# A change to a kernel

A Trainium2 kernel in raw Bass. Each change is traced through the code before it is run; then its result is given, and at the end why.

## The inputs

From the reference program:

~~~python
kernel_name = 'mk_adaln_ffn_d1_seqx_r4_040c91'
~~~

The reference program's inputs, by name, type and shape:

~~~text
x: float32 [8, 256, 512]
cond_2048: float32 [8, 512]
L0_cond_coupling: float32 [512, 512]
L0_cond_bias: float32 [512]
L0_ffn_SU_ug: float32 [512]
L0_ffn_SU_dp: float32 [2048]
L0_ffn_Wscale_ug: float32 [4096]
L0_ffn_Wscale_dp: float32 [512]
L0_ffn_W_up: float32 [2048, 512]
L0_ffn_W_gate: float32 [2048, 512]
L0_ffn_W_down: float32 [512, 2048]
~~~

## The kernel

This version passes the check below. Parts that the changes do not touch are left out, as marked.

~~~python
from contextlib import ExitStack
import numpy as np
import concourse.bass as bass
from concourse import mybir
F32 = mybir.dt.float32
F16 = mybir.dt.float16
BF16 = mybir.dt.bfloat16
ALU = mybir.AluOpType
ACT = mybir.ActivationFunctionType
AX = mybir.AxisListType
P = 128
B = 8
T = 256
N = 512
INTER = 2048
KT = N // P
IT = INTER // P
SW = KT * B
HW = SW // 2
DT = 0.01
EPSILON = 0.08
ALPHA = 0.7
BETA = 0.8
CLAMP = 20.0
S = 64.0
A = [DT / 2, DT / 2, DT, DT / 6]
P_SHIFT = ALPHA / BETA
_E, _Z = EPSILON * DT, EPSILON * BETA * DT
P_SELF = -_Z + _Z ** 2 / 2 - _Z ** 3 / 6 + _Z ** 4 / 24
P_FROM = [_E / 6 * (1 - _Z + _Z ** 2 / 2 - _Z ** 3 / 4), _E / 6 * (2 - _Z + _Z ** 2 / 2),
          _E / 6 * (2 - _Z), _E / 6]
AQ = [A[3], A[0], A[1], A[2]]
BASE = [float(np.float32(AQ[0] / a)) for a in A[:3]]
BASE_EXCESS = BASE[0] + 2 * BASE[1] + 2 * BASE[2] - 1
assert float(np.float32(BASE_EXCESS)) == BASE_EXCESS
BODY_STEPS = 2
SLOTS = 4 * BODY_STEPS
ROWS = 256
RT = ROWS // P
CHUNK_STEPS = ROWS // B
CHUNKS = T // CHUNK_STEPS
BODIES = CHUNK_STEPS // BODY_STEPS
assert BODIES == IT
GU_SHARE = [4, 4, 3, 3, 3, 3, 4, 0]
DOWN_SLOTS = [2, 3, 4, 5, 7, 7]
FILL_SLOTS = [0, 1, 6, 7]
assert sum(GU_SHARE) == 2 * 3 * KT
FP16_TOP = 1024.0
V_BIAS, V_SUUG, V_WUP, V_WGATE, V_SUDP, V_COLS = 0, 4, 8, 24, 40, 56
def build(nc, x_state, x_rows, cond, coupling, w_up, w_gate, w_down, vectors, ws_down, hadamard,
          identity, out):
    with ExitStack() as ctx:
        def sb(name, shape, dt=F32):
            return ctx.enter_context(nc.sbuf_tensor(name, shape, dt))
        def sem(name):
            return ctx.enter_context(nc.semaphore(name))
        raw = sb("raw", [P, IT * N])
# ... lines 58 to 71 left out
        ones = sb("ones", [1, P])
        wsd_row = sb("wsd_row", [1, N])
        wsd_all = sb("wsd_all", [P, N])
# ... lines 75 to 84 left out
        uscale = sb("uscale", [P, IT])
# ... lines 86 to 101 left out
        p_raw = sb("p_raw", [P, SW])
# ... lines 103 to 105 left out
        p_part = sb("p_part", [P, 5, SW])
        p_acc = sb("p_acc", [P, 4, SW])
# ... lines 108 to 112 left out
        sil = sb("sil", [P, ROWS])
        hid = sb("hid", [P, ROWS])
        hid_hi = sb("hid_hi", [P, ROWS], BF16)
        hid_lo = sb("hid_lo", [P, ROWS], BF16)
        x_res = sb("x_res", [P, RT, N])
        y_sb = sb("y_sb", [P, RT, N])
        rec = ctx.enter_context(nc.psum_tensor("rec", [P, 3 * 512], F32))
# ... lines 120 to 123 left out
        def halves(ap):
            return ap.rearrange("p (h c) -> p h c", h=2)
        def half(ap, x):
            return ap[:, x * HW:(x + 1) * HW]
        ps_gate, ps_up, ps_had, ps_y0, ps_y1 = [
            ctx.enter_context(nc.psum_tensor(n, [P, 512], F32))
            for n in ("ps_gate", "ps_up", "ps_had", "ps_y0", "ps_y1")]
        ps_y = [ps_y0, ps_y1]
        vec_in, had_in, ident_in, cond_in, drive_in, wsd_in = [
            sem(n) for n in ("vec_in", "had_in", "ident_in", "cond_in", "drive_in", "wsd_in")]
        raw_in, raw_free, peaks_found, peaks_turned, top_found, top_spread, scale_set, \
            unscale_set, w_hi_split, w_lo_split = [
                sem(n) for n in ("raw_in", "raw_free", "peaks_found", "peaks_turned", "top_found",
                                 "top_spread", "scale_set", "unscale_set", "w_hi_split",
                                 "w_lo_split")]
        fly_add, fly_sub, wd_rotated, wd_copied, d_unscale_set, d_scale_set, wd_hi_split, \
            wd_lo_split = [
                sem(n) for n in ("fly_add", "fly_sub", "wd_rotated", "wd_copied", "d_unscale_set",
                                 "d_scale_set", "wd_hi_split", "wd_lo_split")]
        c_hi_split, c_lo_split, ones_set, wsd_spread, wsd_set, had_set, drive_set, scales_step, \
            table_warm, bias_set = [
                sem(n) for n in ("c_hi_split", "c_lo_split", "ones_set", "wsd_spread", "wsd_set",
                                 "had_set", "drive_set", "scales_step", "table_warm",
                                 "bias_set")]
        def sem_set(name, *shape):
            if not shape:
                return sem(name)
            return [sem_set(f"{name}_{i}", *shape[1:]) for i in range(shape[0])]
# ... lines 152 to 154 left out
        sq_ready, fq_ready, bpush_ready, bfull_ready, ppart_ready, pacc_ready, push_ready = [
            sem_set(n, 4) for n in ("sq_ready", "fq_ready", "bpush_ready", "bfull_ready",
                                    "ppart_ready", "pacc_ready", "push_ready")]
        pdecay_ready, pdrive_ready, pmove_ready, pnext_ready = [
            sem_set(n, 3) for n in ("pdecay_ready", "pdrive_ready", "pmove_ready", "pnext_ready")]
        rclip_ready, acc1_ready, acc2_ready, accpush_ready, pself_ready, praw_ready, p_ready, \
            qhi_ready, qlo_ready = [
                sem(n) for n in ("rclip_ready", "acc1_ready", "acc2_ready", "accpush_ready",
                                 "pself_ready", "praw_ready", "p_ready", "qhi_ready",
                                 "qlo_ready")]
        had_done, xhi_ready, xlo_ready, y_copied, y_scaled, y_ready, x_in, out_done = [
            sem(n) for n in ("had_done", "xhi_ready", "xlo_ready", "y_copied",
                             "y_scaled", "y_ready", "x_in", "out_done")]
        gate_done, up_done, sil_ready, hid_ready, hidhi_ready, hidlo_ready, down_done = [
            sem(n) for n in ("gate_done", "up_done", "sil_ready", "hid_ready",
                             "hidhi_ready", "hidlo_ready", "down_done")]
        block = ctx.enter_context(nc.Block())
        def step_counts(eng, n):
            counts = [n * BODY_STEPS + k + 1 for k in range(BODY_STEPS)]
            return counts if isinstance(n, int) else [eng.snap(c) for c in counts]
        def run_bodies(eng, body, idle=None, peeled=False):
            def chunk(c, recur):
                one = isinstance(c, int) and c == 1
                body(c, 0, c * BODIES, recur, True, not one, not one)
                body(c, 1, c * BODIES + 1, recur, False, True, not one)
                body(c, 2, c * BODIES + 2, recur, False, True, True)
                with eng.Fori(3, BODIES) as j:
                    body(c, j, c * BODIES + j, recur, False, True, True)
            if peeled:
                body(0, None, 0, True, False, False, False, first=True)
            with eng.Fori(int(peeled), BODIES) as n:
                body(0, None, n, True, False, False, False)
            chunk(1, True)
            with eng.Fori(2, CHUNKS) as c:
                chunk(c, True)
            if idle:
                idle()
            chunk(CHUNKS, False)
            c = CHUNKS + 1
            body(c, 0, c * BODIES, False, False, True, True)
            body(c, 1, c * BODIES + 1, False, False, False, True)
            body(c, 2, c * BODIES + 2, False, False, False, False)
        @block.sync
        def _(sp):
# ... lines 199 to 204 left out
            sp.dma_start(ident[:, :], identity).then_inc(ident_in, 16)
            sp.dma_start(wsd_row[:, :], ws_down).then_inc(wsd_in, 16)
            for i, w in enumerate((w_up, w_gate)):
                sp.wait_ge(raw_free, i + 1)
# ... lines 209 to 213 left out
            def chunk_io(h, first):
                if not first:
                    sp.wait_ge(out_done, 16 * h)
                sp.dma_start(x_res[:, :, :],
                             x_rows[bass.ds(h * RT * P, RT * P), :].rearrange("(a p) n -> p a n", p=P)
                             ).then_inc(x_in, 16)
                sp.wait_ge(y_ready, RT * h + RT)
                sp.dma_start(out[bass.ds(h * RT * P, RT * P), :].rearrange("(a p) n -> p a n", p=P),
                             y_sb[:, :, :]).then_inc(out_done, 16)
            chunk_io(0, True)
            with sp.Fori(1, CHUNKS) as h:
                chunk_io(h, False)
            sp.wait_ge(out_done, 16 * CHUNKS)
        @block.scalar
        def _(act):
            act.wait_ge(ones_set, 2)
            act.activation(warm[:, :], warm[:, :], ACT.Silu).then_inc(table_warm, 1)
            for i, hi in enumerate((wu_hi, wg_hi)):
                act.wait_ge(scale_set, i + 1)
                act.activation(hi[:, :], raw[:, :], ACT.Identity,
                               scale=wscale[:, i:i + 1]).then_inc(w_hi_split, 1)
            for i in range(IT):
                act.wait_ge(wd_rotated, i + 1)
                act.activation(raw[:, i * N:(i + 1) * N], [ps_gate, ps_up][i % 2][:, :],
                               ACT.Copy).then_inc(wd_copied, 1)
            act.wait_ge(d_scale_set, 1)
            for i in range(IT):
                act.activation(wd_hi[:, i * N:(i + 1) * N], raw[:, i * N:(i + 1) * N], ACT.Identity,
                               scale=dscale[:, i:i + 1]).then_inc(wd_hi_split, 1)
            act.wait_ge(wsd_spread, 1)
            act.activation(wsd_all[:, :], ps_had[:, :], ACT.Copy).then_inc(wsd_set, 1)
            def q_high(now, at):
                act.wait_ge(rclip_ready, now)
                act.activation(q_parts[:, bass.ds(at, SW)], r_clip[:, :], ACT.Copy,
                               scale=AQ[0] / S).then_inc(qhi_ready, 1)
            def stage(s, now, at):
                i = s % 4
                for x in range(2):
                    act.wait_ge(r_ready[i][x], now)
                    act.activation(t_parts[:, 2 * x:2 * x + 2, 0, :],
                                   half(r[:, i, :], x).rearrange("p (k b) -> p k b", b=B),
                                   ACT.Tanh, scale=AQ[i] / S).then_inc(thi_ready[i][x], 1)
                for x in range(2):
                    act.activation(half(t_full[:, :], x), half(r[:, i, :], x), ACT.Tanh,
                                   scale=AQ[i] / S).then_inc(tfull_ready[i][x], 1)
                c = A[i] * EPSILON
                src = r[:, i, :]
                if i == 0:
                    act.wait_ge(rclip_ready, now)
                    src = r_clip[:, :]
                if i < 3:
                    act.activation(p_drive[:, i, :], src, ACT.Copy,
                                   scale=c * AQ[i]).then_inc(pdrive_ready[i], 1)
                    if i:
                        act.wait_ge(pnext_ready[i], now)
                    else:
                        act.wait_ge(p_ready, now)
                    act.activation(p_decay[:, i, :], p[:, i, :], ACT.Copy,
                                   scale=c * BETA).then_inc(pdecay_ready[i], 1)
                act.activation(p_part[:, i, :], src, ACT.Copy,
                               scale=P_FROM[i] * AQ[i]).then_inc(ppart_ready[i], 1)
                if i == 0:
                    act.activation(p_part[:, 4, :], p[:, 0, :], ACT.Copy,
                                   scale=P_SELF).then_inc(pself_ready, 1)
                if i == 1:
                    act.wait_ge(push_ready[0], now)
                    q_high(now, at)
            def ffn(c, j, n, s, had, gate, down):
                if down and s == 0:
                    act.wait_ge(hid_ready, n - 17)
                    act.wait_ge(down_done, n - 18)
                    act.activation(hid_hi[:, :], hid[:, :], ACT.Copy).then_inc(hidhi_ready, 1)
                if gate and s == 6:
                    act.wait_ge(gate_done, n - 16)
                    act.wait_ge(hid_ready, n - 17)
                    act.activation(sil[:, :], ps_gate[:, 0:ROWS], ACT.Silu,
                                   scale=gscale[:, bass.ds((n - 17) % IT, 1)]).then_inc(sil_ready, 1)
                if had and s in (2, 3):
                    x = s - 2
                    act.wait_ge(had_done, 2 * (c - 1) + x + 1)
                    act.activation(xh_hi_f[:, bass.ds((c - 1) % 2 * (KT * ROWS) + x * 2 * ROWS,
                                                      2 * ROWS)],
                                   ps_had[:, :], ACT.Copy).then_inc(xhi_ready, 1)
                if isinstance(j, int) and j == 2 and s in (0, 2) and not (isinstance(c, int) and c == 1):
                    a = s // 2
                    act.wait_ge(down_done, (c - 1) * BODIES)
                    act.wait_ge(x_in, 16 * (c - 1))
                    act.activation(y_sb[:, a, :], ps_y[a][:, :], ACT.Copy).then_inc(y_copied, 1)
            def body(c, j, n, recur, had, gate, down):
                if recur:
                    now = step_counts(act, n)
                    at = [(c_ - 1) * 2 * SW for c_ in now]
                for s_ in range(SLOTS):
                    if recur:
                        stage(s_, now[s_ // 4], at[s_ // 4])
                    ffn(c, j, n, s_, had, gate, down)
            run_bodies(act, body, lambda: q_high(T + 1, T * 2 * SW))
        @block.tensor
        def _(pe):
            pe.wait_ge(ident_in, 16)
            pe.wait_ge(ones_set, 1)
            for i in range(2):
                pe.wait_ge(peaks_found, i + 1)
                pe.transpose(ps_had[0:1, 0:P], peak[:, i:i + 1], ident[:, :]).then_inc(peaks_turned, 1)
                pe.wait_ge(top_found, i + 1)
                pe.matmul(ps_had[:, 0:1], ones[:, :], top[:, 2 * i + 1:2 * i + 2],
                          start=True, stop=True).then_inc(top_spread, 1)
            pe.wait_ge(had_in, 16)
            pe.wait_ge(fly_add, 4)
            pe.wait_ge(fly_sub, 4)
            for i in range(IT):
                if i >= 2:
                    pe.wait_ge(wd_copied, i - 1)
                pe.matmul([ps_gate, ps_up][i % 2][:, :], h128[:, :], raw[:, i * N:(i + 1) * N],
                          start=True, stop=True).then_inc(wd_rotated, 1)
            pe.wait_ge(wsd_in, 16)
            pe.wait_ge(unscale_set, 2)
            pe.matmul(ps_had[:, :], ones[:, :], wsd_row[:, :], start=True, stop=True).then_inc(wsd_spread, 1)
            pe.wait_ge(wsd_set, 1)
            pe.wait_ge(had_set, 1)
            pe.wait_ge(c_lo_split, 1)
            pe.wait_ge(wd_lo_split, IT)
            def couple(w, x, m, moving, first=False, last=False):
                for a in m:
                    o = (a % 2) * B
                    for kt in (2 * x, 2 * x + 1):
                        done = pe.matmul(
                            prod[a // 2][:, 0:moving, o:o + B], w[:, kt, a * P:(a + 1) * P],
                            t_parts[:, kt, 0:moving, :], start=(first and a % 2 == 0 and kt == 0),
                            stop=(last and a % 2 == 1 and kt == KT - 1), skip_group_check=True)
                return done
            def stage(s, now):
                i = s % 4
                pe.wait_ge(thi_ready[i][0], now)
                couple(c_lo, 0, (0, 1), 1, first=True)
                pe.wait_ge(thi_ready[i][1], now)
                couple(c_lo, 0, (2, 3), 1, first=True)
                couple(c_lo, 1, (0, 1, 2, 3), 1)
                pe.wait_ge(tlo_ready[i][0], now)
                couple(c_hi, 0, (0, 1, 2, 3), 2)
                pe.wait_ge(tlo_ready[i][1], now)
                for h in range(2):
                    couple(c_hi, 1, (2 * h, 2 * h + 1), 2, last=True).then_inc(prod_ready[i][h], 1)
            def rotate(c, x, had_at):
                if x == 0:
                    pe.wait_ge(qlo_ready, c * CHUNK_STEPS + 1)
                    pe.wait_ge(wsd_set, 1)
                if x or not (isinstance(c, int) and c == 1):
                    pe.wait_ge(xlo_ready, 2 * (c - 1) + x)
                base = q_parts[:, bass.ds(had_at, CHUNK_STEPS * 2 * SW)].rearrange(
                    "p (t a k b) -> p t a k b", a=2, k=KT, b=B)
                for o in range(2):
                    for kt in range(KT):
                        sign = bin((2 * x + o) & kt).count("1") % 2
                        for part in range(2):
                            last = pe.matmul(ps_had[:, o * ROWS:(o + 1) * ROWS].rearrange(
# ... lines 370 to 374 left out
                                             skip_group_check=True)
                last.then_inc(had_done, 1)
            def ffn(c, j, n, s, had, gate, down, tile, rows_at, down_tile, had_at):
                if had and s == 2:
                    rotate(c, 0, had_at)
                if gate:
                    for m in range(sum(GU_SHARE[:s]), sum(GU_SHARE[:s + 1])):
                        side, kt, x = m // 12, m // 3 % 4, m % 3
                        a, b = ((0, 0), (1, 0), (0, 1))[x]
                        w = ((wg_hi, wg_lo), (wu_hi, wu_lo))[side][a]
                        bank, ready = ((ps_gate, gate_done), (ps_up, up_done))[side]
                        xs = (xh_hi_f, xh_lo_f)[b]
                        if m == 0:
                            pe.wait_ge(sil_ready, n - 17)
                        if m == 12:
                            pe.wait_ge(hid_ready, n - 17)
                        if isinstance(j, int) and j == 1 and m in (0, 6):
                            pe.wait_ge(xhi_ready, 2 * (c - 1) + 1 + m // 6)
                            pe.wait_ge(xlo_ready, 2 * (c - 1) + 1 + m // 6)
                        last = pe.matmul(bank[:, 0:ROWS],
                                         w[:, kt * INTER:(kt + 1) * INTER][:, bass.ds(tile, P)],
                                         xs[:, bass.ds(rows_at + kt * ROWS, ROWS)],
                                         start=(kt == 0 and x == 0), stop=(kt == 3 and x == 2))
                        if m % 12 == 11:
                            last.then_inc(ready, 1)
                for m in range(6):
                    if not down or DOWN_SLOTS[m] != s:
                        continue
                    a, x = m // 3, m % 3
                    if m == 0:
                        pe.wait_ge(hidhi_ready, n - 17)
                        pe.wait_ge(hidlo_ready, n - 17)
                    first = isinstance(j, int) and j == 2
                    end = isinstance(j, int) and j == 1
                    if first and x == 0 and not (isinstance(c, int) and c == 1):
                        pe.wait_ge(y_copied, RT * (c - 2) + a + 1)
                    last = pe.matmul(ps_y[a][:, :], (hid_hi, hid_hi, hid_lo)[x][:, a * P:(a + 1) * P],
                                     (wd_hi, wd_lo, wd_hi)[x][:, bass.ds(down_tile, N)],
                                     start=(first and x == 0), stop=(end and x == 2),
                                     skip_group_check=True)
                    if m == 5:
                        last.then_inc(down_done, 1)
                if had and s == 2:
                    rotate(c, 1, had_at)
            def keep_clock():
                pe.matmul(ps_had[:, 0:2 * P], had_p[:, 0, :],
                          had_p[:, 0:2, :].rearrange("p k n -> p (k n)"), start=True, stop=True)
            def body(c, j, n, recur, had, gate, down):
                fixed = isinstance(n, int)
                hold = (lambda v: v) if fixed else pe.snap
                now = step_counts(pe, n) if recur else None
                tile = hold((n - 17) % IT * P) if gate else None
                rows_at = hold((n - 17) // BODIES % 2 * (KT * ROWS)) if gate else None
                down_tile = hold((n - 18) % IT * N) if down else None
                had_at = ((c - 1) * CHUNK_STEPS + 1) * 2 * SW if had else None
                if had and not isinstance(c, int):
                    had_at = pe.snap(had_at)
                for s_ in range(SLOTS):
                    if recur:
                        stage(s_, now[s_ // 4])
                    ffn(c, j, n, s_, had, gate, down, tile, rows_at, down_tile, had_at)
                    if recur and gate and s_ in FILL_SLOTS:
                        keep_clock()
            run_bodies(pe, body)
        @block.vector
        def _(dve):
            dve.memset(ones[:, :], 1.0).then_inc(ones_set, 1)
            dve.memset(warm[:, :], 0.0).then_inc(ones_set, 1)
            dve.wait_ge(raw_in, 16)
            c_hi_f, c_lo_f = [c[:, :, :].rearrange("p k n -> p (k n)") for c in (c_hi, c_lo)]
            dve.tensor_scalar(c_hi_f, c_raw, S, None, ALU.mult).then_inc(c_hi_split, 1)
            dve.wait_ge(c_hi_split, 1)
            dve.scalar_tensor_tensor(out=c_lo_f, in0=c_raw, scalar=S, in1=c_hi_f, op0=ALU.mult,
# ... lines 448 to 456 left out
            for kt in range(KT):
                dve.tensor_scalar(drive_v[:, :, kt, :], drive_v[:, :, kt, :],
                                  bias[:, kt:kt + 1], S, ALU.add,
                                  ALU.mult).then_inc(drive_set, 1)
            dve.wait_ge(had_in, 16)
            for kt in range(KT):
# ... lines 463 to 466 left out
            for i, (hi, lo) in enumerate(((wu_hi, wu_lo), (wg_hi, wg_lo))):
                dve.wait_ge(raw_in, 32 + 16 * i)
                dve.tensor_reduce(peak[:, i:i + 1], raw[:, :], AX.X, ALU.max,
                                  apply_absolute_value=True).then_inc(peaks_found, 1)
                dve.wait_ge(peaks_turned, i + 1)
                dve.tensor_reduce(top[:, 2 * i:2 * i + 1], ps_had[0:1, 0:P], AX.X,
                                  ALU.max).then_inc(scales_step, 1)
                dve.wait_ge(scales_step, 2 * i + 1)
                dve.tensor_scalar(top[:, 2 * i + 1:2 * i + 2], top[:, 2 * i:2 * i + 1],
                                  1.0 / FP16_TOP, 1e-30, ALU.mult, ALU.max).then_inc(top_found, 1)
                dve.wait_ge(top_spread, i + 1)
                dve.tensor_copy(unscale[:, i:i + 1], ps_had[:, 0:1]).then_inc(unscale_set, 1)
                dve.wait_ge(unscale_set, i + 1)
                dve.reciprocal(wscale[:, i:i + 1], unscale[:, i:i + 1]).then_inc(scale_set, 1)
                dve.wait_ge(w_hi_split, i + 1)
# ... lines 482 to 489 left out
            for lv in range(4):
# ... lines 491 to 493 left out
                dv = dst[:, :].rearrange("p (g a w) -> p g a w", a=2, w=w)
                if lv:
                    dve.wait_ge(fly_add, lv)
                    dve.wait_ge(fly_sub, lv)
                dve.tensor_tensor(dv[:, :, 0, :], sv[:, :, 0, :], sv[:, :, 1, :],
                                  ALU.add).then_inc(fly_add, 1)
            dve.wait_ge(wd_copied, IT)
            dve.tensor_reduce(dpeak[:, :], raw[:, :].rearrange("p (i n) -> p i n", n=N), AX.X,
                              ALU.max, apply_absolute_value=True).then_inc(scales_step, 1)
            dve.wait_ge(scales_step, 5)
            dve.tensor_scalar(dunscale[:, :], dpeak[:, :], 1.0 / FP16_TOP, 1e-30, ALU.mult,
                              ALU.max).then_inc(d_unscale_set, 1)
            dve.wait_ge(d_unscale_set, 1)
            dve.reciprocal(dscale[:, :], dunscale[:, :]).then_inc(d_scale_set, 1)
            root = float(N) ** -0.5
            dve.tensor_scalar(gscale[:, :], vec[:, V_WGATE:V_WGATE + IT], unscale[:, 1:2], root,
                              ALU.mult, ALU.mult)
            dve.tensor_scalar(utmp[:, 0, :], vec[:, V_WUP:V_WUP + IT], unscale[:, 0:1],
                              root * float(INTER) ** -0.5, ALU.mult, ALU.mult).then_inc(scales_step, 1)
            dve.wait_ge(scales_step, 6)
            dve.tensor_tensor(utmp[:, 1, :], utmp[:, 0, :], vec[:, V_SUDP:V_SUDP + IT],
                              ALU.mult).then_inc(scales_step, 1)
            dve.wait_ge(scales_step, 7)
            dve.tensor_tensor(uscale[:, :], utmp[:, 1, :], dunscale[:, :],
                              ALU.mult).then_inc(scales_step, 1)
            for i in range(IT):
                dve.wait_ge(wd_hi_split, i + 1)
                dve.scalar_tensor_tensor(out=wd_lo[:, i * N:(i + 1) * N],
                                         in0=raw[:, i * N:(i + 1) * N], scalar=dscale[:, i:i + 1],
# ... lines 523 to 526 left out
            for x in range(2):
                dve.tensor_scalar(half(r[:, 0, :], x), half(q_cond[:, :], x), S / AQ[0], None,
                                  ALU.mult).then_inc(r_ready[0][x], 1)
            def t_low(i, x, now):
                dve.wait_ge(tfull_ready[i][x], now)
                dve.tensor_tensor(t_parts[:, 2 * x:2 * x + 2, 1, :],
                                  half(t_full[:, :], x).rearrange("p (k b) -> p k b", b=B),
                                  t_parts[:, 2 * x:2 * x + 2, 0, :],
                                  ALU.subtract).then_inc(tlo_ready[i][x], 1)
            def clip(now, first):
                bound = CLAMP * S / AQ[0]
                dve.wait_ge(r_ready[0][1], now)
                if first:
                    step = dve.tensor_scalar(r_clip[:, :], r[:, 0, :], 1.0, None, ALU.mult)
                else:
                    step = dve.tensor_scalar(r_clip[:, :], r[:, 0, :], bound, -bound, ALU.min,
                                             ALU.max)
                step.then_inc(rclip_ready, 1)
            def q_low(now, at):
                dve.wait_ge(qhi_ready, now)
                dve.scalar_tensor_tensor(out=q_parts[:, bass.ds(at + SW, SW)], in0=r_clip[:, :],
                                         scalar=AQ[0] / S, in1=q_parts[:, bass.ds(at, SW)],
                                         op0=ALU.mult, op1=ALU.subtract).then_inc(qlo_ready, 1)
            def stage(s, now, at, first):
                i = s % 4
                src = r_clip[:, :] if i == 0 else r[:, i, :]
                def square():
                    if i:
                        dve.wait_ge(r_ready[i][1], now)
                    else:
                        dve.wait_ge(rclip_ready, now)
                    dve.scalar_tensor_tensor(out=q_sq[:, i, :], in0=src,
                                             scalar=-(AQ[i] / S) ** 2 / 3, in1=src, op0=ALU.mult,
                                             op1=ALU.mult).then_inc(sq_ready[i], 1)
                def cubic():
                    dve.wait_ge(sq_ready[i], now)
                    dve.scalar_tensor_tensor(out=fq[:, i, :], in0=q_sq[:, i, :], scalar=1.0,
                                             in1=src, op0=ALU.add, op1=ALU.mult).then_inc(fq_ready[i], 1)
                def rest():
                    if i < 3:
                        dve.wait_ge(push_ready[i], now)
                        in0, scale, in1 = r_clip[:, :], BASE[i], push[:, i, :]
                    else:
                        dve.wait_ge(accpush_ready, now)
                        in0, scale, in1 = r[:, 3, :], 2.0, acc_push[:, :]
                    dve.scalar_tensor_tensor(out=base_push[:, i, :], in0=in0, scalar=scale, in1=in1,
                                             op0=ALU.mult, op1=ALU.add).then_inc(bpush_ready[i], 1)
                if i == 0:
                    clip(now, first)
                    square()
                    t_low(i, 0, now)
                    cubic()
                    t_low(i, 1, now)
                    rest()
                elif i < 3:
                    square()
                    rest()
                    cubic()
                    t_low(i, 0, now)
                    t_low(i, 1, now)
                else:
                    square()
                    cubic()
                    t_low(i, 0, now)
                    t_low(i, 1, now)
                    rest()
                dve.wait_ge(fq_ready[i], now)
                dve.wait_ge(bpush_ready[i], now)
                dve.scalar_tensor_tensor(out=b_full, in0=halves(fq[:, i, :]), scalar=AQ[i],
                                         in1=halves(base_push[:, i, :]), op0=ALU.mult,
                                         op1=ALU.add).then_inc(bfull_ready[i], 1)
                if i == 1:
                    dve.scalar_tensor_tensor(out=r_acc[:, 0, :], in0=r_clip[:, :], scalar=-BASE_EXCESS,
                                             in1=r[:, 1, :], op0=ALU.mult,
                                             op1=ALU.add).then_inc(acc1_ready, 1)
                if i == 2:
                    dve.wait_ge(acc1_ready, now)
                    dve.scalar_tensor_tensor(out=r_acc[:, 1, :], in0=r[:, 2, :], scalar=2.0,
                                             in1=r_acc[:, 0, :], op0=ALU.mult,
                                             op1=ALU.add).then_inc(acc2_ready, 1)
                    q_low(now, at)
            def next_r(s, now):
                i = s % 4
                for x in range(2):
                    dve.wait_ge(prod_ready[i][x], now)
                    if x == 0:
                        dve.wait_ge(bfull_ready[i], now)
                    dve.tensor_reduce(half(r[:, (i + 1) % 4, :], x), sum_full[x], AX.X,
                                      ALU.add).then_inc(r_ready[(i + 1) % 4][x], 1)
            def rotated_low(c, x):
                at = (c - 1) % 2 * (KT * ROWS) + x * 2 * ROWS
                dve.wait_ge(xhi_ready, 2 * (c - 1) + x + 1)
                dve.tensor_tensor(xh_lo_f[:, bass.ds(at, 2 * ROWS)], ps_had[:, :],
                                  xh_hi_f[:, bass.ds(at, 2 * ROWS)],
                                  ALU.subtract).then_inc(xlo_ready, 1)
            def hidden(n):
                dve.wait_ge(hidhi_ready, n - 17)
                dve.wait_ge(hidlo_ready, n - 17)
                dve.wait_ge(sil_ready, n - 16)
                dve.wait_ge(up_done, n - 16)
                dve.scalar_tensor_tensor(out=hid[:, :], in0=ps_up[:, 0:ROWS],
                                         scalar=uscale[:, bass.ds((n - 17) % IT, 1)], in1=sil[:, :],
                                         op0=ALU.mult, op1=ALU.mult).then_inc(hid_ready, 1)
            def body(c, j, n, recur, had, gate, down, first=False):
                if recur:
                    now = step_counts(dve, n)
                    at = [(c_ - 1) * 2 * SW for c_ in now]
                    if not isinstance(n, int):
                        at = [dve.snap(a) for a in at]
                for s_ in range(SLOTS):
                    if recur:
                        stage(s_, now[s_ // 4], at[s_ // 4], first and s_ == 0)
                    if had and s_ == 3:
                        rotated_low(c, 1)
                    if gate and s_ == 7:
                        hidden(n)
                    if recur:
                        next_r(s_, now[s_ // 4])
                    if had and s_ == 2:
                        rotated_low(c, 0)
            def last_q():
                clip(T + 1, False)
                q_low(T + 1, T * 2 * SW)
            run_bodies(dve, body, last_q, peeled=True)
        @block.gpsimd
        def _(pool):
            pool.wait_ge(cond_in, 16)
            pool.tensor_scalar(p[:, 0, :], q_cond[:, :], S, -S * P_SHIFT, ALU.mult,
                               ALU.add).then_inc(p_ready, 1)
            pool.wait_ge(raw_in, 64)
            for lv in range(4):
# ... lines 658 to 661 left out
                if lv:
                    pool.wait_ge(fly_add, lv)
                    pool.wait_ge(fly_sub, lv)
                pool.tensor_tensor(dv[:, :, 1, :], sv[:, :, 0, :], sv[:, :, 1, :],
                                   ALU.subtract).then_inc(fly_sub, 1)
            pool.wait_ge(drive_set, KT)
            def wait_apart(signal, count):
                count = pool.snap(count) if not isinstance(count, int) else count
                pool.wait_ge(cond_in, 16)
                pool.wait_ge(signal, count)
            def stage(s, now, at):
                i = s % 4
                if i == 0:
                    pool.wait_ge(p_ready, now)
                    pool.tensor_tensor(push[:, 0, :], drive[:, bass.ds(at, SW)], p[:, 0, :],
                                       ALU.subtract).then_inc(push_ready[0], 1)
                if i < 3:
                    pool.wait_ge(pdrive_ready[i], now)
                    pool.wait_ge(pdecay_ready[i], now)
                    pool.tensor_tensor(p_move[:, i, :], p_drive[:, i, :], p_decay[:, i, :],
                                       ALU.subtract).then_inc(pmove_ready[i], 1)
                    pool.wait_ge(pmove_ready[i], now)
                    pool.tensor_tensor(push[:, i + 1, :], push[:, 0, :], p_move[:, i, :],
                                       ALU.subtract).then_inc(push_ready[i + 1], 1)
                if i < 2:
                    pool.tensor_tensor(p[:, i + 1, :], p[:, 0, :], p_move[:, i, :],
                                       ALU.add).then_inc(pnext_ready[i + 1], 1)
                if i == 2:
                    pool.wait_ge(push_ready[3], now)
                    pool.wait_ge(acc2_ready, now)
                    pool.tensor_tensor(acc_push[:, :], r_acc[:, 1, :], push[:, 3, :],
                                       ALU.add).then_inc(accpush_ready, 1)
                pool.wait_ge(ppart_ready[i], now)
                if i == 0:
                    pool.wait_ge(pself_ready, now)
                else:
                    pool.wait_ge(pacc_ready[i - 1], now)
                pool.tensor_tensor(p_acc[:, i, :], p_part[:, 4, :] if i == 0 else p_acc[:, i - 1, :],
                                   p_part[:, i, :], ALU.add).then_inc(pacc_ready[i], 1)
                if i == 3:
                    pool.wait_ge(pacc_ready[3], now)
                    pool.tensor_tensor(p_raw[:, :], p[:, 0, :], p_acc[:, 3, :],
                                       ALU.add).then_inc(praw_ready, 1)
                    wait_apart(praw_ready, now)
                    pool.tensor_scalar(p[:, 0, :], p_raw[:, :], (CLAMP - P_SHIFT) * S,
                                       (-CLAMP - P_SHIFT) * S, ALU.min, ALU.max).then_inc(p_ready, 1)
            def ffn(c, j, n, s, had, gate, down):
                if down and s == 1:
                    pool.wait_ge(hidhi_ready, n - 17)
                    pool.wait_ge(down_done, n - 18)
                    pool.tensor_tensor(hid_lo[:, :], hid[:, :], hid_hi[:, :],
                                       ALU.subtract).then_inc(hidlo_ready, 1)
                if isinstance(j, int) and j == 2 and s in (3, 5) and not (isinstance(c, int) and c == 1):
                    a = (s - 3) // 2
                    v = RT * (c - 2) + a + 1
                    pool.wait_ge(y_copied, v)
                    pool.tensor_tensor(y_sb[:, a, :], y_sb[:, a, :], wsd_all[:, :],
                                       ALU.mult).then_inc(y_scaled, 1)
                    pool.wait_ge(y_scaled, v)
                    pool.wait_ge(x_in, 16 * (c - 1))
                    pool.tensor_tensor(y_sb[:, a, :], y_sb[:, a, :], x_res[:, a, :],
                                       ALU.add).then_inc(y_ready, 1)
            def body(c, j, n, recur, had, gate, down):
                if recur:
                    now = step_counts(pool, n)
                    at = [(c_ - 1) * SW for c_ in now]
                for s_ in range(SLOTS):
                    if recur:
                        stage(s_, now[s_ // 4], at[s_ // 4])
                    ffn(c, j, n, s_, had, gate, down)
            run_bodies(pool, body)
def _hadamard():
    h = np.ones((1, 1), np.float32)
    while h.shape[0] < P:
        h = np.block([[h, h], [h, -h]])
    return np.ascontiguousarray(h.astype(np.float32))
def kernel(x, cond_2048, L0_cond_coupling, L0_cond_bias, L0_ffn_SU_ug, L0_ffn_SU_dp,
# ... lines 739 to 741 left out
    def columns(v):
        return np.asarray(v).reshape(-1, P).T
# ... lines 744 to 760 left out
    args = {n: nc.dram_tensor("in_" + n, a.shape, mybir.dt.from_np(a.dtype), kind="ExternalInput").ap()
            for n, a in arrays.items()}
    out = nc.dram_tensor("out_rows", (T * B, N), F32, kind="ExternalOutput").ap()
    build(nc, out=out, **args)
    res = run_bass_kernel_spmd(nc, [{"in_" + n: a for n, a in arrays.items()}], core_ids=[0])
    rows = res.results[0]["out_rows"]
    return np.ascontiguousarray(rows.reshape(T, B, N).transpose(1, 0, 2))
~~~

## The check

Each version is built for the chip and then run in the instruction-level simulator with its race detector on. The run must end, and the outputs must be finite and agree with the reference within bounds. A version can fail by a data race, a semaphore race, a deadlock, NaN or inf, wrong values, a read of memory that it has not written, or a refusal by the build. The simulator fills memory that was never written with NaN and refuses most reads of bytes that still belong to an earlier tile.

## Change 1, to the kernel above

~~~diff
--- before.py
+++ after.py
@@ -41,9 +41,9 @@
 CHUNKS = T // CHUNK_STEPS
 BODIES = CHUNK_STEPS // BODY_STEPS
 assert BODIES == IT
-GU_SHARE = [4, 4, 3, 3, 3, 3, 4, 0]
-DOWN_SLOTS = [2, 3, 4, 5, 7, 7]
-FILL_SLOTS = [0, 1, 6, 7]
+GU_SHARE = [5, 5, 5, 4, 5, 0, 0, 0]
+DOWN_SLOTS = [5, 5, 6, 6, 7, 7]
+FILL_SLOTS = [3, 5, 6, 7]
 assert sum(GU_SHARE) == 2 * 3 * KT
 FP16_TOP = 1024.0
 V_BIAS, V_SUUG, V_WUP, V_WGATE, V_SUDP, V_COLS = 0, 4, 8, 24, 40, 56
@@ -136,9 +136,9 @@
                 sem(n) for n in ("raw_in", "raw_free", "peaks_found", "peaks_turned", "top_found",
                                  "top_spread", "scale_set", "unscale_set", "w_hi_split",
                                  "w_lo_split")]
-        fly_add, fly_sub, wd_rotated, wd_copied, d_unscale_set, d_scale_set, wd_hi_split, \
+        fly_add, fly_sub, wd_rotated, wd_scaled, d_unscale_set, d_scale_set, wd_hi_split, \
             wd_lo_split = [
-                sem(n) for n in ("fly_add", "fly_sub", "wd_rotated", "wd_copied", "d_unscale_set",
+                sem(n) for n in ("fly_add", "fly_sub", "wd_rotated", "wd_scaled", "d_unscale_set",
                                  "d_scale_set", "wd_hi_split", "wd_lo_split")]
         c_hi_split, c_lo_split, ones_set, wsd_spread, wsd_set, had_set, drive_set, scales_step, \
             table_warm, bias_set = [
@@ -162,9 +162,8 @@
                 sem(n) for n in ("rclip_ready", "acc1_ready", "acc2_ready", "accpush_ready",
                                  "pself_ready", "praw_ready", "p_ready", "qhi_ready",
                                  "qlo_ready")]
-        had_done, xhi_ready, xlo_ready, y_copied, y_scaled, y_ready, x_in, out_done = [
-            sem(n) for n in ("had_done", "xhi_ready", "xlo_ready", "y_copied",
-                             "y_scaled", "y_ready", "x_in", "out_done")]
+        had_done, xhi_ready, xlo_ready, y_ready, x_in, out_done = [
+            sem(n) for n in ("had_done", "xhi_ready", "xlo_ready", "y_ready", "x_in", "out_done")]
         gate_done, up_done, sil_ready, hid_ready, hidhi_ready, hidlo_ready, down_done = [
             sem(n) for n in ("gate_done", "up_done", "sil_ready", "hid_ready",
                              "hidhi_ready", "hidlo_ready", "down_done")]
@@ -232,16 +231,12 @@
                 act.wait_ge(scale_set, i + 1)
                 act.activation(hi[:, :], raw[:, :], ACT.Identity,
                                scale=wscale[:, i:i + 1]).then_inc(w_hi_split, 1)
-            for i in range(IT):
-                act.wait_ge(wd_rotated, i + 1)
-                act.activation(raw[:, i * N:(i + 1) * N], [ps_gate, ps_up][i % 2][:, :],
-                               ACT.Copy).then_inc(wd_copied, 1)
+            act.wait_ge(wsd_spread, 1)
+            act.activation(wsd_all[:, :], ps_had[:, :], ACT.Copy).then_inc(wsd_set, 1)
             act.wait_ge(d_scale_set, 1)
             for i in range(IT):
                 act.activation(wd_hi[:, i * N:(i + 1) * N], raw[:, i * N:(i + 1) * N], ACT.Identity,
                                scale=dscale[:, i:i + 1]).then_inc(wd_hi_split, 1)
-            act.wait_ge(wsd_spread, 1)
-            act.activation(wsd_all[:, :], ps_had[:, :], ACT.Copy).then_inc(wsd_set, 1)
             def q_high(now, at):
                 act.wait_ge(rclip_ready, now)
                 act.activation(q_parts[:, bass.ds(at, SW)], r_clip[:, :], ACT.Copy,
@@ -279,11 +274,11 @@
                     act.wait_ge(push_ready[0], now)
                     q_high(now, at)
             def ffn(c, j, n, s, had, gate, down):
-                if down and s == 0:
+                if down and s == 3:
                     act.wait_ge(hid_ready, n - 17)
                     act.wait_ge(down_done, n - 18)
                     act.activation(hid_hi[:, :], hid[:, :], ACT.Copy).then_inc(hidhi_ready, 1)
-                if gate and s == 6:
+                if gate and s == 7:
                     act.wait_ge(gate_done, n - 16)
                     act.wait_ge(hid_ready, n - 17)
                     act.activation(sil[:, :], ps_gate[:, 0:ROWS], ACT.Silu,
@@ -294,11 +289,6 @@
                     act.activation(xh_hi_f[:, bass.ds((c - 1) % 2 * (KT * ROWS) + x * 2 * ROWS,
                                                       2 * ROWS)],
                                    ps_had[:, :], ACT.Copy).then_inc(xhi_ready, 1)
-                if isinstance(j, int) and j == 2 and s in (0, 2) and not (isinstance(c, int) and c == 1):
-                    a = s // 2
-                    act.wait_ge(down_done, (c - 1) * BODIES)
-                    act.wait_ge(x_in, 16 * (c - 1))
-                    act.activation(y_sb[:, a, :], ps_y[a][:, :], ACT.Copy).then_inc(y_copied, 1)
             def body(c, j, n, recur, had, gate, down):
                 if recur:
                     now = step_counts(act, n)
@@ -318,17 +308,17 @@
                 pe.wait_ge(top_found, i + 1)
                 pe.matmul(ps_had[:, 0:1], ones[:, :], top[:, 2 * i + 1:2 * i + 2],
                           start=True, stop=True).then_inc(top_spread, 1)
+            pe.wait_ge(wsd_in, 16)
+            pe.wait_ge(unscale_set, 2)
+            pe.matmul(ps_had[:, :], ones[:, :], wsd_row[:, :], start=True, stop=True).then_inc(wsd_spread, 1)
             pe.wait_ge(had_in, 16)
             pe.wait_ge(fly_add, 4)
             pe.wait_ge(fly_sub, 4)
             for i in range(IT):
                 if i >= 2:
-                    pe.wait_ge(wd_copied, i - 1)
+                    pe.wait_ge(wd_scaled, i - 1)
                 pe.matmul([ps_gate, ps_up][i % 2][:, :], h128[:, :], raw[:, i * N:(i + 1) * N],
                           start=True, stop=True).then_inc(wd_rotated, 1)
-            pe.wait_ge(wsd_in, 16)
-            pe.wait_ge(unscale_set, 2)
-            pe.matmul(ps_had[:, :], ones[:, :], wsd_row[:, :], start=True, stop=True).then_inc(wsd_spread, 1)
             pe.wait_ge(wsd_set, 1)
             pe.wait_ge(had_set, 1)
             pe.wait_ge(c_lo_split, 1)
@@ -401,13 +391,12 @@
                     if not down or DOWN_SLOTS[m] != s:
                         continue
                     a, x = m // 3, m % 3
-                    if m == 0:
-                        pe.wait_ge(hidhi_ready, n - 17)
-                        pe.wait_ge(hidlo_ready, n - 17)
+                    if x == 0:
+                        pe.wait_ge(hidlo_ready, 2 * (n - 18) + a + 1)
                     first = isinstance(j, int) and j == 2
                     end = isinstance(j, int) and j == 1
                     if first and x == 0 and not (isinstance(c, int) and c == 1):
-                        pe.wait_ge(y_copied, RT * (c - 2) + a + 1)
+                        pe.wait_ge(y_ready, RT * (c - 2) + a + 1)
                     last = pe.matmul(ps_y[a][:, :], (hid_hi, hid_hi, hid_lo)[x][:, a * P:(a + 1) * P],
                                      (wd_hi, wd_lo, wd_hi)[x][:, bass.ds(down_tile, N)],
                                      start=(first and x == 0), stop=(end and x == 2),
@@ -433,7 +422,7 @@
                     if recur:
                         stage(s_, now[s_ // 4])
                     ffn(c, j, n, s_, had, gate, down, tile, rows_at, down_tile, had_at)
-                    if recur and gate and s_ in FILL_SLOTS:
+                    if recur and gate and s_ in FILL_SLOTS and not (had and s_ == 3):
                         keep_clock()
             run_bodies(pe, body)
         @block.vector
@@ -497,7 +486,12 @@
                     dve.wait_ge(fly_sub, lv)
                 dve.tensor_tensor(dv[:, :, 0, :], sv[:, :, 0, :], sv[:, :, 1, :],
                                   ALU.add).then_inc(fly_add, 1)
-            dve.wait_ge(wd_copied, IT)
+            dve.wait_ge(wsd_set, 1)
+            for i in range(IT):
+                dve.wait_ge(wd_rotated, i + 1)
+                dve.tensor_tensor(raw[:, i * N:(i + 1) * N], [ps_gate, ps_up][i % 2][:, :],
+                                  wsd_all[:, :], ALU.mult).then_inc(wd_scaled, 1)
+            dve.wait_ge(wd_scaled, IT)
             dve.tensor_reduce(dpeak[:, :], raw[:, :].rearrange("p (i n) -> p i n", n=N), AX.X,
                               ALU.max, apply_absolute_value=True).then_inc(scales_step, 1)
             dve.wait_ge(scales_step, 5)
@@ -590,8 +584,8 @@
                     t_low(i, 0, now)
                     t_low(i, 1, now)
                     rest()
+                dve.wait_ge(bpush_ready[i], now)
                 dve.wait_ge(fq_ready[i], now)
-                dve.wait_ge(bpush_ready[i], now)
                 dve.scalar_tensor_tensor(out=b_full, in0=halves(fq[:, i, :]), scalar=AQ[i],
                                          in1=halves(base_push[:, i, :]), op0=ALU.mult,
                                          op1=ALU.add).then_inc(bfull_ready[i], 1)
@@ -620,13 +614,19 @@
                                   xh_hi_f[:, bass.ds(at, 2 * ROWS)],
                                   ALU.subtract).then_inc(xlo_ready, 1)
             def hidden(n):
-                dve.wait_ge(hidhi_ready, n - 17)
-                dve.wait_ge(hidlo_ready, n - 17)
-                dve.wait_ge(sil_ready, n - 16)
-                dve.wait_ge(up_done, n - 16)
+                done = n - 17 if isinstance(n, int) else dve.snap(n - 17)
+                if not (isinstance(n, int) and n == 18):
+                    dve.wait_ge(hidlo_ready, 2 * (n - 18))
+                dve.wait_ge(sil_ready, done)
+                dve.wait_ge(up_done, done)
                 dve.scalar_tensor_tensor(out=hid[:, :], in0=ps_up[:, 0:ROWS],
-                                         scalar=uscale[:, bass.ds((n - 17) % IT, 1)], in1=sil[:, :],
+                                         scalar=uscale[:, bass.ds((n - 18) % IT, 1)], in1=sil[:, :],
                                          op0=ALU.mult, op1=ALU.mult).then_inc(hid_ready, 1)
+            def output(c, a):
+                dve.wait_ge(down_done, (c - 1) * BODIES)
+                dve.wait_ge(x_in, 16 * (c - 1))
+                dve.tensor_tensor(y_sb[:, a, :], ps_y[a][:, :], x_res[:, a, :],
+                                  ALU.add).then_inc(y_ready, 1)
             def body(c, j, n, recur, had, gate, down, first=False):
                 if recur:
                     now = step_counts(dve, n)
@@ -638,8 +638,11 @@
                         stage(s_, now[s_ // 4], at[s_ // 4], first and s_ == 0)
                     if had and s_ == 3:
                         rotated_low(c, 1)
-                    if gate and s_ == 7:
+                    if down and s_ == 1:
                         hidden(n)
+                    if (isinstance(j, int) and j == 2 and s_ in (2, 5)
+                            and not (isinstance(c, int) and c == 1)):
+                        output(c, s_ // 3)
                     if recur:
                         next_r(s_, now[s_ // 4])
                     if had and s_ == 2:
@@ -691,44 +694,40 @@
                     pool.wait_ge(acc2_ready, now)
                     pool.tensor_tensor(acc_push[:, :], r_acc[:, 1, :], push[:, 3, :],
                                        ALU.add).then_inc(accpush_ready, 1)
-                pool.wait_ge(ppart_ready[i], now)
-                if i == 0:
-                    pool.wait_ge(pself_ready, now)
-                else:
-                    pool.wait_ge(pacc_ready[i - 1], now)
-                pool.tensor_tensor(p_acc[:, i, :], p_part[:, 4, :] if i == 0 else p_acc[:, i - 1, :],
-                                   p_part[:, i, :], ALU.add).then_inc(pacc_ready[i], 1)
+                if i < 3:
+                    pool.wait_ge(ppart_ready[i], now)
+                    if i == 0:
+                        pool.wait_ge(pself_ready, now)
+                    else:
+                        pool.wait_ge(pacc_ready[i - 1], now)
+                    pool.tensor_tensor(p_acc[:, i, :], p_part[:, 4, :] if i == 0 else p_acc[:, i - 1, :],
+                                       p_part[:, i, :], ALU.add).then_inc(pacc_ready[i], 1)
                 if i == 3:
+                    pool.wait_ge(pacc_ready[2], now)
+                    pool.tensor_tensor(p_acc[:, 3, :], p[:, 0, :], p_acc[:, 2, :],
+                                       ALU.add).then_inc(pacc_ready[3], 1)
+                    pool.wait_ge(ppart_ready[3], now)
                     pool.wait_ge(pacc_ready[3], now)
-                    pool.tensor_tensor(p_raw[:, :], p[:, 0, :], p_acc[:, 3, :],
+                    pool.tensor_tensor(p_raw[:, :], p_acc[:, 3, :], p_part[:, 3, :],
                                        ALU.add).then_inc(praw_ready, 1)
                     wait_apart(praw_ready, now)
                     pool.tensor_scalar(p[:, 0, :], p_raw[:, :], (CLAMP - P_SHIFT) * S,
                                        (-CLAMP - P_SHIFT) * S, ALU.min, ALU.max).then_inc(p_ready, 1)
             def ffn(c, j, n, s, had, gate, down):
-                if down and s == 1:
+                if down and s in (5, 6):
+                    a = s - 5
+                    rows = slice(a * P, (a + 1) * P)
                     pool.wait_ge(hidhi_ready, n - 17)
-                    pool.wait_ge(down_done, n - 18)
-                    pool.tensor_tensor(hid_lo[:, :], hid[:, :], hid_hi[:, :],
+                    pool.tensor_tensor(hid_lo[:, rows], hid[:, rows], hid_hi[:, rows],
                                        ALU.subtract).then_inc(hidlo_ready, 1)
-                if isinstance(j, int) and j == 2 and s in (3, 5) and not (isinstance(c, int) and c == 1):
-                    a = (s - 3) // 2
-                    v = RT * (c - 2) + a + 1
-                    pool.wait_ge(y_copied, v)
-                    pool.tensor_tensor(y_sb[:, a, :], y_sb[:, a, :], wsd_all[:, :],
-                                       ALU.mult).then_inc(y_scaled, 1)
-                    pool.wait_ge(y_scaled, v)
-                    pool.wait_ge(x_in, 16 * (c - 1))
-                    pool.tensor_tensor(y_sb[:, a, :], y_sb[:, a, :], x_res[:, a, :],
-                                       ALU.add).then_inc(y_ready, 1)
             def body(c, j, n, recur, had, gate, down):
                 if recur:
                     now = step_counts(pool, n)
                     at = [(c_ - 1) * SW for c_ in now]
                 for s_ in range(SLOTS):
+                    ffn(c, j, n, s_, had, gate, down)
                     if recur:
                         stage(s_, now[s_ // 4], at[s_ // 4])
-                    ffn(c, j, n, s_, had, gate, down)
             run_bodies(pool, body)
 def _hadamard():
     h = np.ones((1, 1), np.float32)
~~~

### Trace

1. Hunks in order.
- Constants: GU_SHARE, DOWN_SLOTS and FILL_SLOTS change. They place gate/up matmuls (`ps_gate`, `ps_up`), down matmuls (`ps_y`) and `keep_clock` (`ps_had`).
- Semaphores: `wd_copied` becomes `wd_scaled`; `y_copied` and `y_scaled` go.
- ACT setup: the copy into `raw` goes and `wsd_all` is filled earlier.
- ACT ffn: `hid_hi` moves to slot 3, `sil` to slot 7, and the `y_sb` copy goes.
- PE setup: the `wsd_row` matmul moves before the rotation, which waits `wd_scaled`.
- PE down: waits `hidlo_ready` at `2*(n-18)+a+1`, and `y_ready`.
- PE fill: skipped at slot 3 of a `had` body.
- DVE: multiplies rotated tiles by `wsd_all` into `raw`; swaps two waits; `hidden` moves to slot 1 of the next body; new `output` writes `y_sb`.
- Pool: the `p_acc` order changes, `hid_lo` is split by row half, ffn comes before stage, and the output work goes.

2. Shares: 5+5+5+4+5 = 24, which meets the assert. Gate (m 0..11) ends in slot 2 and up (12..23) in slot 4. Down: m 0,1 in slot 5; m 2,3 in slot 6; m 4,5 in slot 7.

3. Setup `ps_had`. Does the earlier wsd matmul overwrite the spread scale before DVE copies it? `pe.wait_ge(unscale_set, 2)` follows both `tensor_copy` reads. ACT reads after `wsd_spread`, and PE waits `wsd_set` before the main bodies. `wsd_row` is covered by `wsd_in`, and its DMA is issued before the sync queue's raw_free waits. Closed.

4. Setup `raw`. DVE waits `wsd_set`, then `wd_rotated` i+1, so PE has finished reading tile i. PE tile 2 waits `wd_scaled` 1, tile 15 waits 14: each bank has been read before reuse. The operands are one PSUM and one SBUF tensor; the Trainium skill's PSUM page allows one PSUM tensor input to VectorE. The reduce waits `wd_scaled` 16. ACT waits `d_scale_set`, which follows. Nothing ACT does earlier waits on this DVE loop, so no cycle.

5. Values. The removed multiply scaled output column n by wsd[n]. The rotation mixes rows of w_down, so scaling its columns afterwards commutes with it and with the sum. `dpeak` is taken after the scaling, and both `dscale` and `uscale` follow from it. Equivalent up to rounding.

6. `hidden` counts. The first gate body is n=17: `gate_done`, `up_done` and `sil_ready` reach 1. At n=18 (`down`), `hidden(18)` waits `sil_ready` 1 and `up_done` 1, uses `uscale` column 0 and raises `hid_ready` to 1. A middle body n=40 waits 23 and uses column 22%16=6. The last down body is n=145: it waits 128, and gate bodies 17..144 give exactly 128. No missing trip.

7. Can PE overwrite `ps_up` before the delayed `hidden`? In body n, m=12 waits `hid_ready` n-17, which is the increment of `hidden(n)` in the same body. At n=18 it needs 1, given at DVE slot 1; m=12 is in PE slot 2. `ps_gate` is held by `sil_ready` n-17. `sil` at body 18 waits `hid_ready` 1, so its reader is done. At n=17 both waits are 0.

8. `hid` reuse: `hidden(n)` waits `hidlo_ready` 2*(n-18). At n=19 that is 2, both Pool halves of body 18. Pool waited `hidhi_ready`, so the ACT reader is done too. At n=18 there is no earlier reader.

9. Pool lost its `down_done` wait. Is `hid_lo` overwritten while PE reads it? Pool waits `hidhi_ready` n-17; the ACT op behind it waited `down_done` n-18, raised by the last down matmul of the previous body. PE matmuls complete in order per the Trainium skill's TensorE page, so the earlier reads are finished. PE lost the direct `hidhi_ready` wait, but `hidlo_ready` carries it: Pool subtracts `hid_hi` first. Values 1 then 2 at n=18, 255 then 256 at n=145, match the two halves.

10. Deadlock at the moved slots. Pool slot 5 waits ACT slot 3, which needs DVE slot 1 of this body and PE slot 7 of the previous body. PE slot 5 waits Pool slot 5 before its stage, and PE slot 6 waits Pool slot 6, after Pool stage 5, which needs only ACT and Pool work of slots up to 5. DVE slot 1 needs ACT slot 7, PE slot 4 and Pool slot 6, all of the previous body. Every edge points backwards. The bodies without recurrence keep the same edges.

11. `output`. For c=2, j=2, n=34: body 33 raises `down_done` to 16, and the wait is (2-1)*16. `x_in` 16 is chunk 0. For c=9 the wait is 128, met by n=145. `y_ready` gets 1,2 per chunk; sync waits RT*h+2, last 16. PE restarts `ps_y0` in slot 5 after DVE slot 2, and `ps_y1` in slot 6 after DVE slot 5, by `RT*(c-2)+a+1`. Is `y_sb` still being sent out? The load behind `x_in` was issued after `out_done` 16*h, so the previous store has finished. `x_res` is reloaded only after both `y_ready` increments.

12. `keep_clock` on `ps_had`. In a `had` body, `rotate(c, 1)` ends PE slot 2; ACT and DVE read in their slot 3. Could slot 5 overwrite these? PE stage 4 waits `tlo_ready[0]`, from a DVE op queued after `rotated_low(c, 1)`, which waited `xhi_ready`. The VectorE queue is strict FIFO and the next op starts only once the pipe has emptied, so the read is done. Slot 3, where that edge is missing, is excluded by `not (had and s_ == 3)`. In other bodies `ps_had` has no readers.

13. The `rotate` body is partly left out; its order is otherwise unchanged. At a `had` body PE slot 2 waits `hid_ready` (DVE slot 1) before `rotate(c, 1)`, and `xlo_ready` comes from the end of DVE slot 2, whose needs PE has met.

14. Pool chain: `p_acc[3]` = p + `p_acc[2]` after `pacc_ready[2]`; then `p_raw` adds `p_part[3]` after `ppart_ready[3]` and `pacc_ready[3]`. The sum is the same. ACT rewrites `p_part` 3 a step later, after waiting `p_ready`, which follows that read. `p[:, 0, :]` changes only after. The swapped DVE waits are both still present.

15. No fault was found. The riskiest new access is `keep_clock` at slot 5 over `ps_had`, closed by PE's `tlo_ready[0]` wait in stage 4; next is `hid_lo` without `down_done`, closed through `hidhi_ready`. The forecast is a pass, with some doubt left for the omitted lines.

Verdict before the run: it passes the check (chance of passing: 86 in 100).

### Result

The version passed the check.

## Why change 1 passed

A near version failed with a data race:

~~~text
PsumBankConflict: PSUM bank conflict (core 0): PE WRITE(ps_had) and the earlier Activation READ(ps_had) both use PSUM bank 5, partitions 0-31, and nothing orders them: the earlier instruction is Activation instruction #1874 and engine PE is only synchronized with Activation instructions through #1871.
Prior Instruction I-719 : ACT Activation out=[dt.float16@xh_hi_set:R[Activation_tmp_717][[2048, 128], [1, 512]]] in=[dt.float32@ps_had_set:[[512, 128], [1, 512]], 0, 1, 0] func=ActivationFunctionType.Copy  update:S[xhi_ready]++1
[cut]
~~~

From that version to this one:

~~~diff
--- before.py
+++ after.py
@@ -423,5 +423,5 @@
                         stage(s_, now[s_ // 4])
                     ffn(c, j, n, s_, had, gate, down, tile, rows_at, down_tile, had_at)
-                    if recur and gate and s_ in FILL_SLOTS:
+                    if recur and gate and s_ in FILL_SLOTS and not (had and s_ == 3):
                         keep_clock()
             run_bodies(pe, body)
~~~

The easiest place to break is `keep_clock()`, which writes `ps_had`, in a body that also rotates. There `rotate(c, 1)` fills `ps_had` in PE slot 2, and ACT slot 3 copies it into `xh_hi_f` only after its own `stage`. PE's slot 3 waits, `thi_ready[3]` and `tlo_ready[3]`, cover only earlier tanh work.

The near version lacked `not (had and s_ == 3)`. Its message names exactly this pair: PE's write of `ps_had` against ACT's copy into `xh_hi`, #1874, with PE synchronized only through #1871. The likely reading is that #1871 is the second `t_full` tanh, followed by the `p_part` copy, the `hid_hi` copy and then the racing copy. The differing line removes that write. Only chunks 2 to 7 can reach it, since `keep_clock()` also needs `recur` and `gate`.

The next fill is slot 5. By then PE has waited `tlo_ready[0]` of stage 4, raised by DVE work queued behind `rotated_low(c, 1)`, which waited `xhi_ready`. The rule comes from the message, which demands an order between two engines on one PSUM bank and partitions; the Trainium skill's PSUM page likewise reports a collision error for such pairs.

The trace in hindsight. Step 12 decided it: it named both the slot 3 exclusion and the order that protects slot 5. One support there is false as worded: "the next op starts only once the pipe has emptied". The Trainium skill's VectorE page says an op that is not held starts earlier, so the argument keeps only the strict FIFO queue. The counts in steps 6, 9 and 11 (128, 255 then 256, 16) recompute correctly. The run settles the doubt about deadlock in step 10 and the value change in step 5 for the simulator. Step 13 rested partly on the omitted lines of `rotate`, and its `hid_ready` wait is absent in chunk 1's `had` body, where `gate` is false; `rotate(c, 1)` still waits `xlo_ready` there. The chip was not run.

To carry over. When filler matmuls move to other slots, check each one's PSUM bank against readers queued later in the same slot on other engines, and name the wait that covers that particular read rather than an earlier instruction of the same engine.
